# A change to a kernel

A Trainium2 kernel in raw Bass. Each change is traced through the code before it is run; then its result is given, and at the end why.

## The inputs

The reference program's inputs, by name, type and shape:

~~~text
x: float32 [4, 512, 512]
ctx_512: float32 [4, 512, 128]
L0_xattn_W_k: float32 [128, 128]
L0_xattn_b_k: float32 [128]
L0_xattn_ln_gamma: float32 [512]
L0_xattn_ln_beta: float32 [512]
L0_ffn_Wg: float32 [8, 512]
L0_ffn_W1: float32 [8, 352, 512]
L0_ffn_W2: float32 [8, 352, 512]
L0_ffn_W3: float32 [8, 512, 352]
~~~

## The kernel

This version passes the check below. Parts that the changes do not touch are left out, as marked.

~~~python
from contextlib import ExitStack
import numpy as np
import concourse.bass as bass
from concourse import mybir
ALU = mybir.AluOpType
ACT = mybir.ActivationFunctionType
F32, F16, BF16, I32, U32 = mybir.dt.float32, mybir.dt.float16, mybir.dt.bfloat16, mybir.dt.int32, mybir.dt.uint32
AX = mybir.AxisListType
P = 128
B, N, D = 4, 512, 512
C = 128
E, H = 8, 352
T = B * N
TPB = N // P
G = T // P
DC = D // P
HCH = [(0, 128), (128, 128), (256, 96)]
HC = len(HCH)
TOPK = 2
NT = (TOPK * T + E * (P - 1)) // P
NQ = NT + 1
ROW = D + 4
XEPS, SEPS = 1e-5, 1e-6
NTHR = T // P
W12N, W3N = DC * 2 * H, HC * D
WH = W12N // 2
EARLY = 2
XAHEAD = 6
W3_ORDER = (4, 5, 6, 7, 0, 1, 2, 3)
W3_LOAD_SLOT = (8, 10, 11, 12, 13, 14, 15, 16)
GROUPS = ((0, 4), (4, 4), (8, 4), (12, 3), (15, 1))
WARM_GATHER = 12
WARM_SLOT = 12
WARM_START = 48
NSCALE = 2.0 ** 10
WSCALE = 2.0 ** 15
def wait(eng, sem, value):
    if isinstance(value, int) and value <= 0:
        return
    eng.wait_ge(sem, value)
def build(nc, x, xT, ctxT, wkT, bk, gamma, beta, wgT, w12, w3, out):
    ctx = ExitStack()
    with ctx:
        def sb(name, shape, dt=F32):
            return ctx.enter_context(nc.sbuf_tensor(name, shape, dt))
        def sem(name):
            return ctx.enter_context(nc.semaphore(name))
        bank = [ctx.enter_context(nc.psum_tensor(f"bank{i}", [P, 512], F32)) for i in range(8)]
        n_table = nc.dram_tensor("n_table", [T, ROW], F32, kind="Internal").ap()
        Wp = sb("Wp", [P, (E + 1) * 2 * W12N], F16)
        W3 = sb("W3", [P, E * W3N])
        wst = [Wp[:, (e + 1) * 2 * W12N:(e + 2) * 2 * W12N].bitcast(F32) for e in range(E)]
        stage = sb("stage", [P, DC * N + T])
        w3p = [stage[:, o:o + W3N].bitcast(F16) for o in (0, DC * N)]
# ... lines 55 to 71 left out
        L_s = sb("L_s", [P, 2, N])
        x1_s = sb("x1_s", [P, 2, D])
        n_s = sb("n_s", [P, 2, D])
        n_t = [n_s[:, 0, :], n_s[:, 1, :], x1_s[:, 0, :], x1_s[:, 1, :]]
        nT_s = sb("nT_s", [P, 2, D])
# ... lines 77 to 84 left out
        half = sb("half", [P, 1])
# ... lines 86 to 90 left out
        ones = sb("ones", [P, P])
        guard = sb("guard", [P, E])
# ... lines 93 to 97 left out
        winv = sb("winv", [P, E])
        winvh = sb("winvh", [P, E])
        w3sq = sb("w3sq", [P, E])
        w3sum = sb("w3sum", [P, E])
        w3rs = sb("w3rs", [P, E])
        w3sc = sb("w3sc", [P, E])
        w3rec = sb("w3rec", [P, E])
        yinv = sb("yinv", [P, E])
        zero8 = sb("zero8", [P, E])
        ksum = sb("ksum", [P, 1])
        kneg = sb("kneg", [P, 1])
        msq = sb("msq", [P, TPB])
        bn = sb("bn", [P, 2, 6])
        mv = sb("mv", [P, 2, 2])
        va = sb("va", [P, 2])
# ... lines 113 to 156 left out
        ecol = sb("ecol", [P, NQ])
        ecoli = sb("ecoli", [P, NQ], I32)
        COLS = TPB * TOPK
        oh_r = xT_s[:, 0:P * COLS].bitcast(F16).rearrange("p (a r c) -> p a r c", r=P, c=COLS)
        oh_c = xT_s[:, P * COLS:2 * P * COLS].bitcast(F16).rearrange("p (a r c) -> p a r c", r=P, c=COLS)
        cmp_t = beta_s[:, 0:NQ * E].rearrange("p (t e) -> p t e", e=E)
        zrow = prod_s
        w3junk = [Wp[:, 0:W3N].bitcast(BF16), L_s[:, :, :].rearrange("p a n -> p (a n)")[:, 0:W3N // 2].bitcast(BF16)]
        ng = [ng_s[:, k, :] for k in range(3)]
        nTm = [v[:, :].bitcast(F16) for v in (kvg_s, kv_s)]
        act_a = [L_s[:, k, 0:H] for k in range(2)]
        hid = [x1_s[:, k, 0:H] for k in range(2)]
        hT = [n_s[:, k, 0:HC * P].bitcast(F16).rearrange("p (k c m) -> p k (c m)", k=2, m=P) for k in range(2)]
        ym = [oT_s[:, :], kvj_s[:, :, :].rearrange("p a n -> p (a n)")]
        wm = sb("wm", [P, 2])
        wsel = sb("wsel", [P, 2])
        wmul = sb("wmul", [P, 2])
        s_const = sem("s_const")
        s_key = sem("s_key")
        s_gam = sem("s_gam")
# ... lines 177 to 181 left out
        s_w3 = [sem(f"s_w3_{i}") for i in range(E)]
        s_wq, s_wqp, s_wsum, s_wmax, s_wrs, s_wsc, s_wrec, s_winv = [
            sem(n) for n in ("s_wq", "s_wqp", "s_wsum", "s_wmax", "s_wrs", "s_wsc", "s_wrec", "s_winv")]
        s_hi, s_lo = sem("s_hi"), sem("s_lo")
        s_w3q, s_w3qp, s_w3s, s_w3r, s_w3sc, s_w3rec, s_yinv, s_yt = [
            sem(n) for n in ("s_w3q", "s_w3qp", "s_w3s", "s_w3r", "s_w3sc", "s_w3rec", "s_yinv", "s_yt")]
        s_w3h, s_w3l = sem("s_w3h"), sem("s_w3l")
# ... lines 189 to 196 left out
        s_bn, s_mv, s_va, s_al, s_S, s_T, s_L, s_E, s_ei, s_x1 = [
            sem(n) for n in ("s_bn", "s_mv", "s_va", "s_al", "s_S", "s_T", "s_L", "s_E", "s_ei", "s_x1")]
        s_xn, s_sq, s_vd, s_vr, s_rs, s_n, s_nTp, s_nT, s_scp, s_sc, s_top, s_ti = [
            sem(n) for n in ("s_xn", "s_sq", "s_vd", "s_vr", "s_rs", "s_n", "s_nTp", "s_nT", "s_scp", "s_sc", "s_top", "s_ti")]
# ... lines 201 to 203 left out
                             "s_sel", "s_tabT", "s_gp", "s_et", "s_eoff", "s_esp", "s_jcol")]
        s_idx = sem("s_idx")
        s_ng = [sem(f"s_ng{i}") for i in range(3)]
        s_mTp, s_mT, s_ml, s_ap, s_a, s_bp, s_h, s_hTp, s_hT, s_hl, s_yp, s_y, s_ws, s_wm = [
            sem(n) for n in ("s_mTp", "s_mT", "s_ml", "s_ap", "s_a", "s_bp", "s_h", "s_hTp", "s_hT", "s_hl", "s_yp", "s_y", "s_ws", "s_wm")]
        s_sct = sem("s_sct")
        NCONST = 20
        def hold(eng, site, *waits):
            for s, v in waits:
                wait(eng, s, v)
            if all(isinstance(v, int) for _, v in waits):
                return
            if eng is nc.vector or eng.engine == nc.vector.engine:
                eng.memset(spare_v[:, site:site + 1], 0.0)
            else:
                eng.tensor_tensor(spare_p[0:1, site:site + 1], half[0:1, :], half[0:1, :], ALU.add)
        def lag(b, i, k):
            while k > i:
                b, i = b - 1, i + TPB
            return b, i - k
        def lead(b, i, k=1):
            return (b, i + k) if i + k < TPB else (b + 1, i + k - TPB)
        def real(b):
            return 0 <= b < B
        def body_slots(b):
            return [(b - 1, TPB - 1)] + [(b, i) for i in range(TPB - 1)]
        def batches(slot):
            for b in range(B + 2):
                for b_, i in body_slots(b)[:1 if b > B else TPB]:
                    slot(b_, i)
        def g_of(b, i):
            return b * TPB + i
        def score_bank(g):
            return bank[2 + g % 3] if g > G - TPB else bank[7]
        def ring_free(eng, q):
            eng.wait_ge(s_eoff, 3)
            eng.wait_ge(s_op, B)
            wait(eng, s_tab, min(q - 1, 2))
        def ybank(t):
            return bank[7] if t % 2 else bank[4]
        block = ctx.enter_context(nc.Block())
# ... lines 245 to 258 left out
            def load_w12(e):
                eng.dma_start(wst[e], w12[e]).then_inc(s_w[e], 16)
# ... lines 261 to 280 left out
            def router_store(b):
                eng.wait_ge(s_w2, b + 1)
                eng.wait_ge(s_wi, len(GROUPS) if b == B - 1 else b + 1)
                eng.dma_start(nrows[bass.ds(b * TPB, TPB), :, D:ROW].rearrange("g p k -> p g k"),
                              wrow[:, bass.ds(b * TPB, TPB), :]).then_inc(s_wst, 16)
# ... lines 286 to 291 left out
        def _(eng):
# ... lines 293 to 317 left out
            def scale(b, i):
                g, k = g_of(b, i), i % 2
                eng.wait_ge(s_va, g + 1)
                wait(eng, s_T, g - 1)
                eng.tensor_tensor(alpha[:, k:k + 1], va[:, k:k + 1], half[:, :], ALU.pow).then_inc(s_al, 1)
            def norm(b, i):
                g, k = g_of(b, i), i % 2
                eng.wait_ge(s_sq, g + 1)
                eng.tensor_tensor(vd[:, k:k + 1], ssq[:, k:k + 1], inv_d[:, :], ALU.mult).then_inc(s_vd, 1)
                eng.wait_ge(s_vd, g + 1)
                eng.tensor_tensor(vr[:, k:k + 1], vd[:, k:k + 1], eps_x[:, :], ALU.add).then_inc(s_vr, 1)
                eng.wait_ge(s_vr, g + 1)
                wait(eng, s_n, g - 1)
                eng.tensor_tensor(rstd[:, k:k + 1], vr[:, k:k + 1], half[:, :], ALU.pow).then_inc(s_rs, 1)
                hold(eng, 0, (s_rs, g + 1), (s_stn[g % 4], 16 * (g // 4)), (s_nTp, g - 3))
                eng.tensor_scalar(n_t[g % 4], x_s[g], xneg[:, k:k + 1], rstd[:, k:k + 1], ALU.add, ALU.mult).then_inc(s_n, 1)
            def gamma_keys(b):
                eng.wait_ge(s_kvc, b + 1)
                wait(eng, s_ngam, 2)
                wait(eng, s_S, TPB * b)
                eng.tensor_tensor(kvg_s[:, :], kv_s[:, :], gam_s[:, :], ALU.mult).then_inc(s_kvg, 1)
            def slot(b, i):
# ... lines 340 to 343 left out
                if n == 2 * E - 1:
                    eng.wait_ge(s_wmax, 1)
                    eng.tensor_tensor(wrs[:, :], wsum[:, :], half[:, 0:1].to_broadcast([P, E]), ALU.pow).then_inc(s_wrs, 1)
                b1, i1 = lag(b, i, 1)
                if real(b1):
# ... lines 349 to 361 left out
            def gather(t):
                if t >= NT:
                    return
                wait(eng, s_mTp, t - 2)
                wait(eng, s_wm, t - 2)
                eng.indirect_dma_start(out=ng[t % 3], out_offset=None, in_=n_table,
                                       in_offset=bass.IndirectOffsetOnAxis(ap=gidx[:, t:t + 1], axis=0)).then_inc(s_ng[t % 3], 16)
            gather(0)
            gather(1)
            gather(2)
            eng.wait_ge(s_w3s, 1)
            eng.tensor_tensor(w3rs[:, :], w3sum[:, :], half[:, 0:1].to_broadcast([P, E]), ALU.pow).then_inc(s_w3r, 1)
            for g in range(G):
                eng.wait_ge(s_xl[g], 32)
            eng.wait_ge(s_idx, 2)
            for t in range(NT):
                gather(t + 3)
                eng.wait_ge(s_y, t + 1)
                wait(eng, s_sct, 16 * t)
                eng.indirect_dma_start(out=out, out_offset=bass.IndirectOffsetOnAxis(ap=sidx[:, t:t + 1], axis=0),
                                       in_=ym[t % 2], in_offset=None, compute_op=ALU.add).then_inc(s_sct, 16)
        @block.scalar
        def _(eng):
            eng.wait_ge(s_const, 4)
            eng.activation(spare_a[:, 0:1], half[:, :], ACT.Exp)
            def kv_evac(b):
                eng.wait_ge(s_kvp, b + 1)
                wait(eng, s_kvg, b)
                wait(eng, s_kneg, b)
                eng.activation(kv_s[:, :], bank[0][:, :], ACT.Identity, bias=bk_s[:, 0:1], accum_out=ksum[:, 0:1]).then_inc(s_kv, 1)
            def kvj_evac(b):
                eng.wait_ge(s_kvjp, b + 1)
                wait(eng, s_op, b)
                eng.activation(kvj_s[:, :, :].rearrange("p a n -> p (a n)"), bank[1][:, :], ACT.Copy).then_inc(s_kvj, 1)
            def o_evac(b):
                eng.wait_ge(s_op, b + 1)
                wait(eng, s_S, TPB * b)
                wait(eng, s_prod, b)
                eng.activation(oT_s[:, :], bank[1][:, :], ACT.Copy).then_inc(s_o, 1)
            def scaled(b, i):
                g, k = g_of(b, i), i % 2
                eng.wait_ge(s_S, g + 1)
                eng.wait_ge(s_al, g + 1)
                wait(eng, s_x1, g - 1)
                eng.activation(L_s[:, k, :], bank[2 + g % 3][:, :], ACT.Copy, scale=alpha[:, k:k + 1]).then_inc(s_T, 1)
            def slot(b, i):
                n = TPB * (b + 1) + i - (TPB - 1)
# ... lines 409 to 411 left out
                if real(b3):
                    g = g_of(b3, i3)
                    eng.wait_ge(s_nTp, g + 1)
                    eng.wait_ge(s_scp, g + 1)
                    eng.activation(nT_s[:, i3 % 2, :], bank[6][:, :], ACT.Copy).then_inc(s_nT, 1)
                if i == 0 and real(b - 2):
                    router_exp(b - 2)
                if real(b):
# ... lines 420 to 422 left out
                    eng.activation(L_s[:, k, :], L_s[:, k, :], ACT.Exp, scale=-1.0, bias=lmin[:, k:k + 1],
                                   accum_out=esum[:, k:k + 1]).then_inc(s_E, 1)
                bn_, in_ = lead(b, i)
                if real(bn_):
# ... lines 427 to 430 left out
                if real(b1):
# ... lines 432 to 435 left out
                    eng.activation(junk[:, :], x_s[g], ACT.Square, bias=xneg[:, k:k + 1],
                                   accum_out=ssq[:, k:k + 1]).then_inc(s_sq, 1)
                if i == 3 and real(b + 2):
                    kv_evac(b + 2)
                if i == 0 and real(b + 1):
                    kvj_evac(b + 1)
                if n == 18:
                    w12_high(0, 0)
                    w12_high(0, 1)
                if n == 19:
                    w3_square(3)
            def w3_square(k):
                e = W3_ORDER[k]
                eng.wait_ge(s_w3[e], 16)
                wait(eng, s_w3q, k)
                if k == 0:
                    eng.wait_ge(s_wq, 2 * E)
                if k > 2:
                    eng.wait_ge(s_x1, G)
                eng.activation(w3junk[k > 2], W3[:, e * W3N:(e + 1) * W3N], ACT.Square, accum_out=w3sq[:, e:e + 1]).then_inc(s_w3q, 1)
            def router_exp(b):
                eng.wait_ge(s_dl, b + 1)
                cols = bass.ds(b * TPB, TPB)
                eng.activation(edl[:, cols], dlt[:, cols], ACT.Exp).then_inc(s_ed, 1)
            def squares(k, h):
                eng.wait_ge(s_w[k], 16)
                wait(eng, s_wq, 2 * k + h)
                eng.activation(wjunk, wst[k][:, h * WH:(h + 1) * WH], ACT.Square,
                               accum_out=wsq[:, k, h:h + 1]).then_inc(s_wq, 1)
            def w12_high(k, h):
                if k >= E:
                    return
                eng.wait_ge(s_wsc, 1)
                wait(eng, s_lo, 2 * k - 1)
                eng.activation(Wp[:, 2 * k * W12N + h * WH:2 * k * W12N + (h + 1) * WH], wst[k][:, h * WH:(h + 1) * WH],
                               ACT.Copy, scale=wscale[:, k:k + 1]).then_inc(s_hi, 1)
            def weight_loads(n):
                if n == 0 or (n % 2 == 1 and 3 + n // 2 < E):
                    e = 2 if n == 0 else 3 + n // 2
                    eng.dma_start(wst[e], w12[e]).then_inc(s_w[e], 16)
                if n in W3_LOAD_SLOT:
                    e = W3_ORDER[W3_LOAD_SLOT.index(n)]
                    if e < TPB:
                        for g in range(e * W3N // D, (e + 1) * W3N // D):
                            eng.wait_ge(s_xl[g], 32)
                        eng.wait_ge(s_n, (e + 1) * W3N // D)
                    eng.dma_start(W3[:, e * W3N:(e + 1) * W3N], w3[e]).then_inc(s_w3[e], 16)
            def weights(n):
                if n // 2 + 1 < E:
                    squares(n // 2 + 1, n % 2)
                if 2 * E - 3 < n < 2 * E + 1:
                    w3_square(n - 2 * E + 2)
            eng.wait_ge(s_key, 16 * 3)
            kv_evac(0)
            kvj_evac(0)
            o_evac(0)
            squares(0, 0)
            squares(0, 1)
            batches(slot)
            router_exp(B - 1)
            for k in range(4, E):
                w3_square(k)
            def mT_evac(t):
                if t < NT:
                    eng.wait_ge(s_mTp, t + 1)
                    wait(eng, s_bp, t - 1)
                    eng.activation(nTm[t % 2][:, 0:D], bank[5][:, :], ACT.Copy, scale=NSCALE).then_inc(s_mT, 1)
            def w3_high(t, e, c):
                if t < NT:
                    wait(eng, s_yp, t - 1)
                    eng.activation(w3p[t % 2][:, c * D:(c + 1) * D], W3[:, bass.ds(e * W3N + c * D, D)], ACT.Copy,
                                   scale=w3sc[:, bass.ds(e, 1)]).then_inc(s_w3h, 1)
            def tile(t):
                r, e = t % 2, None
                if t < NT:
                    e = eng.value_load(ecoli[0:1, t:t + 1], min_val=0, max_val=E - 1)
                    eng.wait_ge(s_ap, t + 1)
                    wait(eng, s_h, t - 1)
                    eng.activation(act_a[r], bank[r][:, 0:H], ACT.Silu, scale=winv[:, bass.ds(e, 1)]).then_inc(s_a, 1)
                if t > 0:
                    eng.wait_ge(s_hTp, t)
                    wait(eng, s_yp, t - 2)
                    eng.activation(hT[1 - r][:, 0, :], bank[6][:, 0:HC * P], ACT.Copy).then_inc(s_hT, 1)
                if t == 0:
                    mT_evac(1)
                w3_high(t, e, 0)
                w12_high(t + EARLY, 0)
                w3_high(t, e, 1)
                if t > 0:
                    mT_evac(t + 1)
                w3_high(t, e, 2)
                w12_high(t + EARLY, 1)
                if t > 0:
                    eng.wait_ge(s_yp, t)
                    eng.wait_ge(s_wm, t)
                    wait(eng, s_sct, 16 * (t - 2))
                    eng.activation(ym[1 - r], ybank(t - 1)[:, :], ACT.Copy, scale=wm[:, 1 - r:2 - r]).then_inc(s_y, 1)
            eng.wait_ge(s_et, 1)
            eng.wait_ge(s_tab, len(GROUPS))
            eng.wait_ge(s_winv, 2)
            for g in range(G - TPB, G):
                eng.wait_ge(s_xl[g], 32)
            mT_evac(0)
            w12_high(1, 0)
            w12_high(1, 1)
            eng.activation(spare_a[:, 1:2], half[:, :], ACT.Silu)
            eng.wait_ge(s_w3sc, 1)
            for t in range(NT + 1):
                tile(t)
        @block.vector
        def _(eng):
            def centre_keys(b):
                eng.wait_ge(s_kv, b + 1)
                eng.tensor_scalar(kneg[:, :], ksum[:, :], -1.0 / N, None, ALU.mult).then_inc(s_kneg, 1)
                eng.wait_ge(s_kneg, b + 1)
                eng.tensor_scalar(kv_s[:, :], kv_s[:, :], kneg[:, 0:1], None, ALU.add).then_inc(s_kvc, 1)
            def gram_copy(b):
                eng.wait_ge(s_Gp, b + 1)
                wait(eng, s_ogp, b)
                eng.tensor_scalar(G_s[:, :], bank[0][:, 0:C], 1.0 / N, None, ALU.mult).then_inc(s_G, 1)
            def square_in(b):
                eng.wait_ge(s_ogp, b + 1)
                eng.wait_ge(s_o, b + 1)
                wait(eng, s_mp, b)
                eng.tensor_tensor(prod_s[:, :], bank[0][:, :], oT_s[:, :], ALU.mult).then_inc(s_prod, 1)
            def mean_square(b):
                eng.wait_ge(s_mp, b + 1)
                eng.tensor_scalar(msq[:, :], bank[1][:, 0:TPB], N * SEPS * XEPS, None, ALU.add).then_inc(s_msq, 1)
            def x_stats(b, i):
                g, k = g_of(b, i), i % 2
                eng.wait_ge(s_xl[g], 16)
                eng.bn_stats(bn[:, k, :], x_s[g]).then_inc(s_bn, 1)
                hold(eng, 3, (s_bn, g + 1))
                eng.bn_aggr(mv[:, k, :], bn[:, k, :]).then_inc(s_mv, 1)
            def scale_in(b, i):
                g, k = g_of(b, i), i % 2
                eng.wait_ge(s_mv, g + 1)
                eng.wait_ge(s_msq, b + 1)
                wait(eng, s_al, g - 1)
                eng.tensor_scalar(va[:, k:k + 1], mv[:, k, 1:2], N * SEPS, msq[:, i:i + 1], ALU.mult, ALU.add).then_inc(s_va, 1)
            def classes(q):
                g0, m = GROUPS[q]
                i0 = g0 % TPB
                eng.wait_ge(s_ti, g0 + m + 1)
                eng.tensor_copy(wrow[:, g0:g0 + m, 2:4], topi[:, i0:i0 + m, 0:2]).then_inc(s_wi, 1)
                eng.wait_ge(s_wi, q + 1)
                eng.tensor_tensor(oh[:, g0:g0 + m, :, :], wrow[:, g0:g0 + m, 2:4, None].to_broadcast([P, m, TOPK, E]),
                                  iota[:, None, None, 0:E].to_broadcast([P, m, TOPK, E]), ALU.is_equal).then_inc(s_oh, 1)
            def class_sums(q):
                g0, m = GROUPS[q]
                eng.wait_ge(s_oh, q + 1)
                with nc.allow_low_precision(reason="whole numbers up to 32"):
                    eng.tensor_reduce(csum[:, q, :], oh[:, 0:g0 + m, :, :].rearrange("p g k e -> p e (g k)"), AX.X, ALU.add).then_inc(s_cs, 1)
            def router(b):
                cols = bass.ds(b * TPB, TPB)
                eng.wait_ge(s_ti, TPB * (b + 1) + 1)
                eng.tensor_tensor(dlt[:, cols], top[:, :, 1],
                                  top[:, :, 0], ALU.subtract).then_inc(s_dl, 1)
# ... lines 594 to 624 left out
            def router_weights(b):
                cols = bass.ds(b * TPB, TPB)
                eng.wait_ge(s_ed, b + 1)
                eng.tensor_scalar(wden[:, cols], edl[:, cols], 1.0, None, ALU.add).then_inc(s_wd, 1)
                eng.wait_ge(s_wd, b + 1)
                w1 = wrow[:, cols, 0:1].rearrange("p g a -> p (g a)")
                w2 = wrow[:, cols, 1:2].rearrange("p g a -> p (g a)")
                eng.reciprocal(w1, wden[:, cols]).then_inc(s_w1, 1)
                eng.wait_ge(s_w1, b + 1)
                eng.tensor_tensor(w2, edl[:, cols], w1, ALU.mult).then_inc(s_w2, 1)
            def weight_sums():
                eng.wait_ge(s_wqp, 1)
                eng.tensor_reduce(wsum[:, :], bank[7][:, E:3 * E].rearrange("p (e h) -> p e h", h=2), AX.X, ALU.add).then_inc(s_wsum, 1)
                eng.wait_ge(s_wsum, 1)
                eng.tensor_tensor(wsum[:, :], wsum[:, :], guard[:, :], ALU.max).then_inc(s_wmax, 1)
            def weight_scale():
                eng.wait_ge(s_wrs, 1)
                eng.tensor_scalar(wscale[:, :], wrs[:, :], WSCALE, None, ALU.mult).then_inc(s_wsc, 1)
                eng.tensor_scalar(winvh[:, :], wrs[:, :], 2.0 ** 7 / (WSCALE * NSCALE), None, ALU.mult).then_inc(s_winv, 1)
                eng.reciprocal(wrec[:, :], wrs[:, :]).then_inc(s_wrec, 1)
                eng.wait_ge(s_wrec, 1)
                eng.tensor_scalar(winv[:, :], wrec[:, :], 1.0 / (WSCALE * NSCALE), None, ALU.mult).then_inc(s_winv, 1)
            def w12_low(k, h):
                if k >= E:
                    return
                eng.wait_ge(s_hi, 2 * k + h + 1)
                wait(eng, s_lo, 2 * k)
                cols = slice(h * WH, (h + 1) * WH)
                high = Wp[:, 2 * k * W12N:(2 * k + 1) * W12N]
                low = Wp[:, (2 * k + 1) * W12N:(2 * k + 2) * W12N]
                eng.scalar_tensor_tensor(low[:, cols], wst[k][:, cols], wscale[:, k:k + 1], high[:, cols],
                                         ALU.mult, ALU.subtract).then_inc(s_lo, 1)
# ... lines 657 to 739 left out
            def then(ins):
                steps[0] += 1
                ins.then_inc(s_r, 1)
                eng.wait_ge(s_r, steps[0])
# ... lines 744 to 756 left out
            eng.tensor_scalar(sel[:, :], iota[:, 0:NQ], jcol[:, 0:1], qstart[:, 0:1], ALU.subtract, ALU.is_equal).then_inc(s_sel, 1)
            eng.wait_ge(s_tab, len(GROUPS))
            eng.tensor_copy(tabT[:, :], bank[5][:, 0:P]).then_inc(s_tabT, 1)
            eng.wait_ge(s_gp, 1)
            eng.tensor_scalar(gidx[:, :], bank[6][:, 0:NQ], -1.0, 0.0, ALU.add, ALU.max).then_inc(s_idx, 1)
            then(eng.tensor_scalar(tfree[:, 0:NQ], bank[6][:, 0:NQ], 0.0, dump1[:, 0:1], ALU.is_equal, ALU.mult))
            eng.scalar_tensor_tensor(sidx[:, :], bank[6][:, 0:NQ], -1.0, tfree[:, 0:NQ], ALU.add, ALU.add).then_inc(s_idx, 1)
            then(eng.tensor_tensor(cmp_t, iota[:, 0:NQ, None].to_broadcast([P, NQ, E]),
                                   tend[:, None, :].to_broadcast([P, NQ, E]), ALU.is_ge))
            then(eng.tensor_reduce(ecol[:, :], cmp_t, AX.X, ALU.add))
            then(eng.tensor_scalar(ecol[:, :], ecol[:, :], float(E - 1), None, ALU.min))
            eng.tensor_copy(ecoli[:, :], ecol[:, :]).then_inc(s_et, 1)
            def w3_sums():
                eng.wait_ge(s_w3qp, 1)
                eng.tensor_tensor(w3sum[:, :], bank[4][:, 0:E], guard[:, :], ALU.max).then_inc(s_w3s, 1)
            def w3_scale():
                eng.wait_ge(s_w3r, 1)
                eng.tensor_scalar(w3sc[:, :], w3rs[:, :], WSCALE, None, ALU.mult).then_inc(s_w3sc, 1)
                eng.reciprocal(w3rec[:, :], w3rs[:, :]).then_inc(s_w3rec, 1)
                eng.wait_ge(s_winv, 2)
                eng.scalar_tensor_tensor(yinv[:, :], winv[:, :], 2.0 ** 28, winv[:, :], ALU.mult, ALU.mult).then_inc(s_yt, 1)
                eng.wait_ge(s_yt, 1)
                eng.wait_ge(s_w3rec, 1)
                eng.tensor_tensor(yinv[:, :], yinv[:, :], w3rec[:, :], ALU.mult).then_inc(s_yinv, 1)
            def w3_low(t, e, c):
                r = t % 2
                eng.wait_ge(s_w3h, HC * t + c + 1)
                eng.scalar_tensor_tensor(w3p[r][:, W3N + c * D:W3N + (c + 1) * D], W3[:, bass.ds(e * W3N + c * D, D)],
                                         w3sc[:, bass.ds(e, 1)], w3p[r][:, c * D:(c + 1) * D], ALU.mult, ALU.subtract).then_inc(s_w3l, 1)
            def low_rows(t):
                if t < NT:
                    eng.wait_ge(s_mT, t + 1)
                    eng.scalar_tensor_tensor(nTm[t % 2][:, D:2 * D], bank[5][:, :], NSCALE, nTm[t % 2][:, 0:D], ALU.mult,
                                             ALU.subtract).then_inc(s_ml, 1)
            def tile(t):
                r = t % 2
                if t < NT:
                    e = eng.value_load(ecoli[0:1, t:t + 1], min_val=0, max_val=E - 1)
                    eng.wait_ge(s_ng[t % 3], 16 * (t // 3 + 1))
                    wait(eng, s_wm, t)
                    eng.tensor_scalar(wsel[:, :], ng[t % 3][:, D + 2:D + 4], ecol[:, t:t + 1], yinv[:, bass.ds(e, 1)],
                                      ALU.is_equal, ALU.mult).then_inc(s_ws, 1)
                    eng.wait_ge(s_ws, t + 1)
                    wait(eng, s_y, t - 1)
                    eng.tensor_tensor_reduce(wmul[:, :], wsel[:, :], ng[t % 3][:, D:D + 2], 1.0, 0.0, ALU.mult, ALU.add,
                                             wm[:, r:r + 1]).then_inc(s_wm, 1)
                if t > 0:
                    eng.wait_ge(s_hT, t)
                    eng.tensor_tensor(hT[1 - r][:, 1, :], bank[6][:, 0:HC * P], hT[1 - r][:, 0, :], ALU.subtract).then_inc(s_hl, 1)
                if t < NT:
                    w3_low(t, e, 0)
                    if t == 0:
                        low_rows(1)
                    eng.wait_ge(s_a, t + 1)
                    eng.wait_ge(s_bp, t + 1)
                    wait(eng, s_hTp, t - 1)
                    eng.scalar_tensor_tensor(hid[r], bank[2 + r][:, 0:H], winvh[:, bass.ds(e, 1)], act_a[r], ALU.mult, ALU.mult).then_inc(s_h, 1)
                    w12_low(t + EARLY, 0)
                    if t > 0:
                        low_rows(t + 1)
                    w3_low(t, e, 1)
                    w3_low(t, e, 2)
                    w12_low(t + EARLY, 1)
            eng.wait_ge(s_et, 1)
            w12_low(0, 0)
            w12_low(0, 1)
            low_rows(0)
            w3_sums()
            w12_low(1, 0)
            w3_scale()
            w12_low(1, 1)
            eng.wait_ge(s_yinv, 1)
            for t in range(NT + 1):
                tile(t)
        @block.tensor
        def _(eng):
            tabled = []
            def warm(moving, times, home=5):
                for _ in range(times):
                    eng.matmul(bank[home][:, P:P + moving.shape[-1]], ones16[:, :], moving, start=home != 5 or not tabled, stop=True,
                               skip_group_check=True)
            def rank(q):
# ... lines 839 to 855 left out
                for k in range(TOPK):
                    mm = eng.matmul(bank[0][:, 0:m * E], below[:, :], oh[:, g0:g0 + m, k, :], start=False, stop=(k == TOPK - 1))
                mm.then_inc(s_rank, 1)
            def counts():
                eng.wait_ge(s_msq, B)
                eng.wait_ge(s_cs, len(GROUPS) - 1)
                eng.wait_ge(s_oh, len(GROUPS))
                eng.matmul(bank[1][:, 0:E], ones16[:, :], csum[:, len(GROUPS) - 2, :], start=True, stop=False)
                for k in range(TOPK):
                    mm = eng.matmul(bank[1][:, 0:E], ones16[:, :], oh[:, G - 1, k, :], start=False, stop=(k == TOPK - 1))
                mm.then_inc(s_cntp, 1)
            def table(q):
                g0, m = GROUPS[q]
                i0, a = g0 % TPB * TOPK, g0 // TPB % 2
                eng.wait_ge(s_ohc, q + 1)
                eng.wait_ge(s_ohr, q + 1)
                for c in range(m * TOPK):
                    mm = eng.matmul(bank[5][:, 0:P], oh_c[:, a, :, i0 + c], oh_r[:, a, :, i0 + c], start=(q == 0 and c == 0),
                                    stop=(q == len(GROUPS) - 1 and c == m * TOPK - 1), skip_group_check=True)
                tabled.append(q)
                mm.then_inc(s_tab, 1)
            def keys(b):
                wait(eng, s_prod, b)
                eng.matmul(bank[0][:, :], wk_s[:, :], ctx_s[:, bass.ds(b * N, N)], start=True, stop=True).then_inc(s_kvp, 1)
            def turn_keys(b):
                eng.wait_ge(s_kvc, b + 1)
                wait(eng, s_msq, b)
                for c in range(TPB):
                    mm = eng.transpose(bank[1][:, c * C:(c + 1) * C], kv_s[:, c * P:(c + 1) * P], ident[:, :])
                mm.then_inc(s_kvjp, 1)
            def gram(b):
                if b == B - 1:
                    eng.wait_ge(s_pick, 1)
                eng.wait_ge(s_kvj, b + 1)
                eng.wait_ge(s_kv, b + 1)
                for c in range(TPB):
                    mm = eng.matmul(bank[0][:, 0:C], kvj_s[:, c, :], kvj_s[:, c, :], start=(c == 0), stop=(c == TPB - 1))
                mm.then_inc(s_Gp, 1)
            def outs(b):
                eng.wait_ge(s_xT, 16 * (b + 1))
                eng.wait_ge(s_kvj, b + 1)
                for c in range(DC):
                    mm = eng.matmul(bank[1][:, :], kvj_s[:, c, :], xT_s[:, c * N:(c + 1) * N], start=(c == 0), stop=(c == DC - 1))
                mm.then_inc(s_op, 1)
            def gram_outs(b):
                eng.wait_ge(s_G, b + 1)
                eng.wait_ge(s_o, b + 1)
                eng.matmul(bank[0][:, :], G_s[:, :], oT_s[:, :], start=True, stop=True).then_inc(s_ogp, 1)
            def squares(b):
                eng.wait_ge(s_prod, b + 1)
                for i in range(TPB):
                    mm = eng.matmul(bank[1][:, i:i + 1], prod_s[:, i * P:(i + 1) * P], ones[:, 0:1], start=True, stop=True)
                mm.then_inc(s_mp, 1)
            def sims(b, i):
                g = g_of(b, i)
                eng.wait_ge(s_o, b + 1)
                eng.wait_ge(s_kvg, b + 1)
                wait(eng, s_T, g - 2)
                eng.matmul(bank[2 + g % 3][:, :], oT_s[:, i * P:(i + 1) * P], kvg_s[:, :], start=True, stop=True).then_inc(s_S, 1)
            def turn_n(b, i):
                if real(b):
                    g, k = g_of(b, i), i % 2
                    eng.wait_ge(s_n, g + 1)
                    wait(eng, s_nT, g)
                    for c in range(DC):
                        mm = eng.transpose(bank[6][:, c * P:(c + 1) * P], n_t[g % 4][:, c * P:(c + 1) * P], ident[:, :])
                    mm.then_inc(s_nTp, 1)
            def weight_norms(n):
                wait(eng, s_sc, n - 4)
                eng.wait_ge(s_wq, 2 * E)
                eng.matmul(bank[7][:, E:3 * E], ones[:, :], wsq[:, :, :].rearrange("p e h -> p (e h)"), start=True, stop=True).then_inc(s_wqp, 1)
            def router(b, i):
                g = g_of(b, i)
                eng.wait_ge(s_nT, g + 1)
                if score_bank(g) is bank[7]:
                    eng.wait_ge(s_sc, g + 1)
                else:
                    eng.wait_ge(s_T, G)
                for c in range(DC):
                    mm = eng.matmul(score_bank(g)[:, 0:E], nT_s[:, i % 2, c * P:(c + 1) * P], wg_s[:, c, :], start=(c == 0), stop=(c == DC - 1))
                mm.then_inc(s_scp, 1)
# ... lines 937 to 1002 left out
            eng.wait_ge(s_tabT, 1)
            eng.matmul(bank[6][:, 0:NQ], tabT[:, :], sel[:, :], start=True, stop=True).then_inc(s_gp, 1)
            warm(oh[:, :, :, :].rearrange("p g k e -> p (g k e)"), WARM_GATHER, 7)
            def turn_rows(t):
                if t < NT:
                    eng.wait_ge(s_ng[t % 3], 16 * (t // 3 + 1))
                    wait(eng, s_ml, t)
                    for c in range(DC):
                        mm = eng.transpose(bank[5][:, c * P:(c + 1) * P], ng[t % 3][:, c * P:(c + 1) * P], ident[:, :])
                    mm.then_inc(s_mTp, 1)
            def up(e, which, r):
                for c in range(DC):
                    n_high, n_low = [nTm[r][:, k * D + c * P:k * D + (c + 1) * P] for k in range(2)]
                    w_high, w_low = [Wp[:, bass.ds(e * (2 * W12N) + (k * W12N + (2 * c + which) * H), H)] for k in range(2)]
                    for k, (n_, w_) in enumerate(((n_high, w_high), (n_high, w_low), (n_low, w_high))):
                        mm = eng.matmul(bank[2 * which + r][:, 0:H], n_, w_, start=(c == 0 and k == 0),
                                        stop=(c == DC - 1 and k == 2))
                return mm
            def tile(t):
                r = t % 2
                if t < NT:
                    e = eng.value_load(ecoli[0:1, t:t + 1], min_val=0, max_val=E - 1)
                    eng.wait_ge(s_ml, t + 1)
                    if t < E:
                        eng.wait_ge(s_lo, 2 * t + 2)
                    wait(eng, s_a, t - 1)
                    up(e, 0, r).then_inc(s_ap, 1)
                if t == 0:
                    turn_rows(1)
                if t > 0:
                    eng.wait_ge(s_h, t)
                    wait(eng, s_hl, t - 1)
                    for c, (h0, n) in enumerate(HCH):
                        mm = eng.transpose(bank[6][0:n, c * P:(c + 1) * P], hid[1 - r][:, h0:h0 + n], ident[:, :])
                    mm.then_inc(s_hTp, 1)
                if t < NT:
                    wait(eng, s_h, t - 1)
                    up(e, 1, r).then_inc(s_bp, 1)
                if t > 0:
                    turn_rows(t + 1)
                    eng.wait_ge(s_w3l, HC * t)
                    eng.wait_ge(s_hl, t)
                    wait(eng, s_y, t - 2)
                    for c, (h0, n) in enumerate(HCH):
                        h_high, h_low = [hT[1 - r][0:n, k, c * P:(c + 1) * P] for k in range(2)]
                        w_high, w_low = [w3p[1 - r][0:n, k * W3N + c * D:k * W3N + (c + 1) * D] for k in range(2)]
                        for k, (h_, w_) in enumerate(((h_high, w_high), (h_low, w_high), (h_high, w_low))):
                            mm = eng.matmul(ybank(t - 1)[:, :], h_, w_, start=(c == 0 and k == 0),
                                            stop=(c == HC - 1 and k == 2))
                    mm.then_inc(s_yp, 1)
            eng.wait_ge(s_et, 1)
            eng.wait_ge(s_idx, 2)
            turn_rows(0)
            eng.wait_ge(s_w3q, E)
            eng.matmul(bank[4][:, 0:E], ones[:, :], w3sq[:, :], start=True, stop=True).then_inc(s_w3qp, 1)
            for t in range(NT + 1):
                tile(t)
def kernel(x, ctx_512, L0_xattn_W_k, L0_xattn_b_k, L0_xattn_ln_gamma, L0_xattn_ln_beta, L0_ffn_Wg, L0_ffn_W1, L0_ffn_W2, L0_ffn_W3):
    import concourse.bacc as bacc
    from concourse.bass_utils import run_bass_kernel_spmd
    def chunks(a):
        return np.ascontiguousarray(a.reshape(-1, P, a.shape[-1]).transpose(1, 0, 2))
    x = np.asarray(x)
    w1, w2, w3 = np.asarray(L0_ffn_W1), np.asarray(L0_ffn_W2), np.asarray(L0_ffn_W3)
    w12 = np.stack([w1.transpose(0, 2, 1), w2.transpose(0, 2, 1)], axis=2)
    w3t = w3.transpose(0, 2, 1)
    arrays = {
        "x": np.ascontiguousarray(x.reshape(T, D)),
        "xT": np.stack([chunks(x[b].T).reshape(P, DC * N) for b in range(B)]),
        "ctxT": np.ascontiguousarray(np.asarray(ctx_512).reshape(T, C).T),
        "wkT": np.ascontiguousarray(np.asarray(L0_xattn_W_k).T),
        "bk": np.asarray(L0_xattn_b_k).reshape(P, 1),
        "gamma": np.asarray(L0_xattn_ln_gamma).reshape(1, N),
        "beta": np.asarray(L0_xattn_ln_beta).reshape(1, N),
        "wgT": chunks(np.asarray(L0_ffn_Wg).T),
        "w12": np.stack([chunks(w12[e].reshape(D, 2 * H)).reshape(P, DC * 2 * H) for e in range(E)]),
        "w3": np.stack([chunks(np.concatenate([w3t[e], np.zeros((HC * P - H, D), w3t.dtype)])).reshape(P, W3N) for e in range(E)]),
    }
    nc = bacc.Bacc("TRN2", target_bir_lowering=False, num_devices=1, dynamic_dma_scratch_size=8192)
    aps = [nc.dram_tensor(f"in_{k}", v.shape, F32, kind="ExternalInput").ap() for k, v in arrays.items()]
    out = nc.dram_tensor("out_0", [T + P, D], F32, kind="ExternalOutput").ap()
    build(nc, *aps, out)
    r = run_bass_kernel_spmd(nc, [{f"in_{k}": v for k, v in arrays.items()}], core_ids=[0])
    return r.results[0]["out_0"][:T].reshape(B, N, D)
~~~

## The check

Each version is built for the chip and then run in the instruction-level simulator with its race detector on. The run must end, and the outputs must be finite and agree with the reference within bounds. A version can fail by a data race, a semaphore race, a deadlock, NaN or inf, wrong values, a read of memory that it has not written, or a refusal by the build. The simulator fills memory that was never written with NaN and refuses most reads of bytes that still belong to an earlier tile. The race detector takes semaphore waits and drains, with what follows from them, as order. Queue order serves between TensorE's matmuls and transposes, except in the row-tile case below; on another engine it does not order a compute instruction's write after an earlier compute instruction's read, whatever the distance. It also counts as data races, when nothing orders them, two engines on one PSUM bank and 32-partition quadrant, reads included; two matmuls from different row tiles of one tiling mode into one bank and quadrant; and two Pool instructions in which different Q7 cores both read or both write the same 16 partitions, the cores being counted from each operand's start partition. A wait on an engine's compute instruction covers its earlier compute instructions. Most reads of SBUF or PSUM bytes last written under another tensor's name are refused, padding included.

## Change 1, to the kernel above

~~~diff
--- before.py
+++ after.py
@@ -25,9 +25,11 @@
 W12N, W3N = DC * 2 * H, HC * D
 WH = W12N // 2
 EARLY = 2
+PLAIN = E
 XAHEAD = 6
 W3_ORDER = (4, 5, 6, 7, 0, 1, 2, 3)
 W3_LOAD_SLOT = (8, 10, 11, 12, 13, 14, 15, 16)
+W3_SQUARES = ((0,), (1,), (2,), (3,), (4,), (5, 6), (7,))
 GROUPS = ((0, 4), (4, 4), (8, 4), (12, 3), (15, 1))
 WARM_GATHER = 12
 WARM_SLOT = 12
@@ -103,6 +105,7 @@
         w3sc = sb("w3sc", [P, E])
         w3rec = sb("w3rec", [P, E])
         yinv = sb("yinv", [P, E])
+        yraw = sb("yraw", [P, E])
         zero8 = sb("zero8", [P, E])
         ksum = sb("ksum", [P, 1])
         kneg = sb("kneg", [P, 1])
@@ -161,12 +164,13 @@
         oh_c = xT_s[:, P * COLS:2 * P * COLS].bitcast(F16).rearrange("p (a r c) -> p a r c", r=P, c=COLS)
         cmp_t = beta_s[:, 0:NQ * E].rearrange("p (t e) -> p t e", e=E)
         zrow = prod_s
-        w3junk = [Wp[:, 0:W3N].bitcast(BF16), L_s[:, :, :].rearrange("p a n -> p (a n)")[:, 0:W3N // 2].bitcast(BF16)]
+        w3junk = nT_s[:, :, :].rearrange("p a n -> p (a n)")[:, 0:W3N // 2].bitcast(BF16)
         ng = [ng_s[:, k, :] for k in range(3)]
         nTm = [v[:, :].bitcast(F16) for v in (kvg_s, kv_s)]
         act_a = [L_s[:, k, 0:H] for k in range(2)]
         hid = [x1_s[:, k, 0:H] for k in range(2)]
         hT = [n_s[:, k, 0:HC * P].bitcast(F16).rearrange("p (k c m) -> p k (c m)", k=2, m=P) for k in range(2)]
+        hTf = [n_s[:, k, 0:HC * P] for k in range(2)]
         ym = [oT_s[:, :], kvj_s[:, :, :].rearrange("p a n -> p (a n)")]
         wm = sb("wm", [P, 2])
         wsel = sb("wsel", [P, 2])
@@ -207,6 +211,7 @@
         s_mTp, s_mT, s_ml, s_ap, s_a, s_bp, s_h, s_hTp, s_hT, s_hl, s_yp, s_y, s_ws, s_wm = [
             sem(n) for n in ("s_mTp", "s_mT", "s_ml", "s_ap", "s_a", "s_bp", "s_h", "s_hTp", "s_hT", "s_hl", "s_yp", "s_y", "s_ws", "s_wm")]
         s_sct = sem("s_sct")
+        s_yraw = sem("s_yraw")
         NCONST = 20
         def hold(eng, site, *waits):
             for s, v in waits:
@@ -369,13 +374,14 @@
             gather(0)
             gather(1)
             gather(2)
-            eng.wait_ge(s_w3s, 1)
-            eng.tensor_tensor(w3rs[:, :], w3sum[:, :], half[:, 0:1].to_broadcast([P, E]), ALU.pow).then_inc(s_w3r, 1)
             for g in range(G):
                 eng.wait_ge(s_xl[g], 32)
             eng.wait_ge(s_idx, 2)
             for t in range(NT):
                 gather(t + 3)
+                if t == PLAIN - 2:
+                    eng.wait_ge(s_w3s, 1)
+                    eng.tensor_tensor(w3rs[:, :], w3sum[:, :], half[:, 0:1].to_broadcast([P, E]), ALU.pow).then_inc(s_w3r, 1)
                 eng.wait_ge(s_y, t + 1)
                 wait(eng, s_sct, 16 * t)
                 eng.indirect_dma_start(out=out, out_offset=bass.IndirectOffsetOnAxis(ap=sidx[:, t:t + 1], axis=0),
@@ -442,17 +448,11 @@
                 if n == 18:
                     w12_high(0, 0)
                     w12_high(0, 1)
-                if n == 19:
-                    w3_square(3)
             def w3_square(k):
                 e = W3_ORDER[k]
                 eng.wait_ge(s_w3[e], 16)
                 wait(eng, s_w3q, k)
-                if k == 0:
-                    eng.wait_ge(s_wq, 2 * E)
-                if k > 2:
-                    eng.wait_ge(s_x1, G)
-                eng.activation(w3junk[k > 2], W3[:, e * W3N:(e + 1) * W3N], ACT.Square, accum_out=w3sq[:, e:e + 1]).then_inc(s_w3q, 1)
+                eng.activation(w3junk, W3[:, e * W3N:(e + 1) * W3N], ACT.Square, accum_out=w3sq[:, e:e + 1]).then_inc(s_w3q, 1)
             def router_exp(b):
                 eng.wait_ge(s_dl, b + 1)
                 cols = bass.ds(b * TPB, TPB)
@@ -483,8 +483,6 @@
             def weights(n):
                 if n // 2 + 1 < E:
                     squares(n // 2 + 1, n % 2)
-                if 2 * E - 3 < n < 2 * E + 1:
-                    w3_square(n - 2 * E + 2)
             eng.wait_ge(s_key, 16 * 3)
             kv_evac(0)
             kvj_evac(0)
@@ -493,15 +491,13 @@
             squares(0, 1)
             batches(slot)
             router_exp(B - 1)
-            for k in range(4, E):
-                w3_square(k)
             def mT_evac(t):
                 if t < NT:
                     eng.wait_ge(s_mTp, t + 1)
                     wait(eng, s_bp, t - 1)
                     eng.activation(nTm[t % 2][:, 0:D], bank[5][:, :], ACT.Copy, scale=NSCALE).then_inc(s_mT, 1)
             def w3_high(t, e, c):
-                if t < NT:
+                if PLAIN <= t < NT:
                     wait(eng, s_yp, t - 1)
                     eng.activation(w3p[t % 2][:, c * D:(c + 1) * D], W3[:, bass.ds(e * W3N + c * D, D)], ACT.Copy,
                                    scale=w3sc[:, bass.ds(e, 1)]).then_inc(s_w3h, 1)
@@ -515,9 +511,11 @@
                 if t > 0:
                     eng.wait_ge(s_hTp, t)
                     wait(eng, s_yp, t - 2)
-                    eng.activation(hT[1 - r][:, 0, :], bank[6][:, 0:HC * P], ACT.Copy).then_inc(s_hT, 1)
+                    eng.activation(hTf[1 - r] if t <= PLAIN else hT[1 - r][:, 0, :], bank[6][:, 0:HC * P], ACT.Copy).then_inc(s_hT, 1)
                 if t == 0:
                     mT_evac(1)
+                if t == PLAIN:
+                    eng.wait_ge(s_w3sc, 1)
                 w3_high(t, e, 0)
                 w12_high(t + EARLY, 0)
                 w3_high(t, e, 1)
@@ -525,6 +523,8 @@
                     mT_evac(t + 1)
                 w3_high(t, e, 2)
                 w12_high(t + EARLY, 1)
+                for k in W3_SQUARES[t] if t < len(W3_SQUARES) else ():
+                    w3_square(k)
                 if t > 0:
                     eng.wait_ge(s_yp, t)
                     eng.wait_ge(s_wm, t)
@@ -539,7 +539,7 @@
             w12_high(1, 0)
             w12_high(1, 1)
             eng.activation(spare_a[:, 1:2], half[:, :], ACT.Silu)
-            eng.wait_ge(s_w3sc, 1)
+            eng.wait_ge(s_ti, G + 1)
             for t in range(NT + 1):
                 tile(t)
         @block.vector
@@ -768,19 +768,21 @@
             eng.tensor_copy(ecoli[:, :], ecol[:, :]).then_inc(s_et, 1)
             def w3_sums():
                 eng.wait_ge(s_w3qp, 1)
-                eng.tensor_tensor(w3sum[:, :], bank[4][:, 0:E], guard[:, :], ALU.max).then_inc(s_w3s, 1)
+                eng.tensor_tensor(w3sum[:, :], bank[6][:, HC * P:HC * P + E], guard[:, :], ALU.max).then_inc(s_w3s, 1)
+            def raw_scale():
+                eng.wait_ge(s_winv, 2)
+                eng.scalar_tensor_tensor(yraw[:, :], winv[:, :], 2.0 ** 43, winv[:, :], ALU.mult, ALU.mult).then_inc(s_yraw, 1)
             def w3_scale():
                 eng.wait_ge(s_w3r, 1)
                 eng.tensor_scalar(w3sc[:, :], w3rs[:, :], WSCALE, None, ALU.mult).then_inc(s_w3sc, 1)
                 eng.reciprocal(w3rec[:, :], w3rs[:, :]).then_inc(s_w3rec, 1)
-                eng.wait_ge(s_winv, 2)
-                eng.scalar_tensor_tensor(yinv[:, :], winv[:, :], 2.0 ** 28, winv[:, :], ALU.mult, ALU.mult).then_inc(s_yt, 1)
-                eng.wait_ge(s_yt, 1)
                 eng.wait_ge(s_w3rec, 1)
-                eng.tensor_tensor(yinv[:, :], yinv[:, :], w3rec[:, :], ALU.mult).then_inc(s_yinv, 1)
+                eng.scalar_tensor_tensor(yinv[:, :], yraw[:, :], 2.0 ** -15, w3rec[:, :], ALU.mult, ALU.mult).then_inc(s_yinv, 1)
             def w3_low(t, e, c):
                 r = t % 2
-                eng.wait_ge(s_w3h, HC * t + c + 1)
+                if t < PLAIN:
+                    return
+                eng.wait_ge(s_w3h, HC * (t - PLAIN) + c + 1)
                 eng.scalar_tensor_tensor(w3p[r][:, W3N + c * D:W3N + (c + 1) * D], W3[:, bass.ds(e * W3N + c * D, D)],
                                          w3sc[:, bass.ds(e, 1)], w3p[r][:, c * D:(c + 1) * D], ALU.mult, ALU.subtract).then_inc(s_w3l, 1)
             def low_rows(t):
@@ -794,13 +796,16 @@
                     e = eng.value_load(ecoli[0:1, t:t + 1], min_val=0, max_val=E - 1)
                     eng.wait_ge(s_ng[t % 3], 16 * (t // 3 + 1))
                     wait(eng, s_wm, t)
-                    eng.tensor_scalar(wsel[:, :], ng[t % 3][:, D + 2:D + 4], ecol[:, t:t + 1], yinv[:, bass.ds(e, 1)],
+                    if t == PLAIN:
+                        w3_scale()
+                        eng.wait_ge(s_yinv, 1)
+                    eng.tensor_scalar(wsel[:, :], ng[t % 3][:, D + 2:D + 4], ecol[:, t:t + 1], (yraw if t < PLAIN else yinv)[:, bass.ds(e, 1)],
                                       ALU.is_equal, ALU.mult).then_inc(s_ws, 1)
                     eng.wait_ge(s_ws, t + 1)
                     wait(eng, s_y, t - 1)
                     eng.tensor_tensor_reduce(wmul[:, :], wsel[:, :], ng[t % 3][:, D:D + 2], 1.0, 0.0, ALU.mult, ALU.add,
                                              wm[:, r:r + 1]).then_inc(s_wm, 1)
-                if t > 0:
+                if t > PLAIN:
                     eng.wait_ge(s_hT, t)
                     eng.tensor_tensor(hT[1 - r][:, 1, :], bank[6][:, 0:HC * P], hT[1 - r][:, 0, :], ALU.subtract).then_inc(s_hl, 1)
                 if t < NT:
@@ -817,15 +822,16 @@
                     w3_low(t, e, 1)
                     w3_low(t, e, 2)
                     w12_low(t + EARLY, 1)
+                    if t == PLAIN - 1:
+                        w3_sums()
             eng.wait_ge(s_et, 1)
             w12_low(0, 0)
             w12_low(0, 1)
             low_rows(0)
-            w3_sums()
+            raw_scale()
             w12_low(1, 0)
-            w3_scale()
             w12_low(1, 1)
-            eng.wait_ge(s_yinv, 1)
+            eng.wait_ge(s_yraw, 1)
             for t in range(NT + 1):
                 tile(t)
         @block.tensor
@@ -1018,8 +1024,26 @@
                         mm = eng.matmul(bank[2 * which + r][:, 0:H], n_, w_, start=(c == 0 and k == 0),
                                         stop=(c == DC - 1 and k == 2))
                 return mm
-            def tile(t):
+            def down(t, e):
                 r = t % 2
+                if t < PLAIN:
+                    eng.wait_ge(s_hT, t + 1)
+                    wait(eng, s_y, t - 1)
+                    for c, (h0, n) in enumerate(HCH):
+                        mm = eng.matmul(ybank(t)[:, :], hTf[r][0:n, c * P:(c + 1) * P], W3[0:n, bass.ds(e * W3N + c * D, D)], start=(c == 0),
+                                        stop=(c == HC - 1))
+                    return mm
+                eng.wait_ge(s_w3l, HC * (t - PLAIN + 1))
+                eng.wait_ge(s_hl, t - PLAIN + 1)
+                wait(eng, s_y, t - 1)
+                for c, (h0, n) in enumerate(HCH):
+                    h_high, h_low = [hT[r][0:n, k, c * P:(c + 1) * P] for k in range(2)]
+                    w_high, w_low = [w3p[r][0:n, k * W3N + c * D:k * W3N + (c + 1) * D] for k in range(2)]
+                    for k, (h_, w_) in enumerate(((h_high, w_high), (h_low, w_high), (h_high, w_low))):
+                        mm = eng.matmul(ybank(t)[:, :], h_, w_, start=(c == 0 and k == 0), stop=(c == HC - 1 and k == 2))
+                return mm
+            def tile(t, before):
+                r, e = t % 2, None
                 if t < NT:
                     e = eng.value_load(ecoli[0:1, t:t + 1], min_val=0, max_val=E - 1)
                     eng.wait_ge(s_ml, t + 1)
@@ -1031,7 +1055,12 @@
                     turn_rows(1)
                 if t > 0:
                     eng.wait_ge(s_h, t)
-                    wait(eng, s_hl, t - 1)
+                    wait(eng, s_hT, t - 1)
+                    wait(eng, s_hl, t - 1 - PLAIN)
+                    if t == PLAIN - 1:
+                        eng.wait_ge(s_w3q, E)
+                        eng.matmul(bank[6][:, HC * P:HC * P + E], ones[:, :], w3sq[:, :], start=True, stop=True,
+                                   skip_group_check=True).then_inc(s_w3qp, 1)
                     for c, (h0, n) in enumerate(HCH):
                         mm = eng.transpose(bank[6][0:n, c * P:(c + 1) * P], hid[1 - r][:, h0:h0 + n], ident[:, :])
                     mm.then_inc(s_hTp, 1)
@@ -1040,23 +1069,16 @@
                     up(e, 1, r).then_inc(s_bp, 1)
                 if t > 0:
                     turn_rows(t + 1)
-                    eng.wait_ge(s_w3l, HC * t)
-                    eng.wait_ge(s_hl, t)
-                    wait(eng, s_y, t - 2)
-                    for c, (h0, n) in enumerate(HCH):
-                        h_high, h_low = [hT[1 - r][0:n, k, c * P:(c + 1) * P] for k in range(2)]
-                        w_high, w_low = [w3p[1 - r][0:n, k * W3N + c * D:k * W3N + (c + 1) * D] for k in range(2)]
-                        for k, (h_, w_) in enumerate(((h_high, w_high), (h_low, w_high), (h_high, w_low))):
-                            mm = eng.matmul(ybank(t - 1)[:, :], h_, w_, start=(c == 0 and k == 0),
-                                            stop=(c == HC - 1 and k == 2))
-                    mm.then_inc(s_yp, 1)
+                    down(t - 1, before).then_inc(s_yp, 1)
+                return e
             eng.wait_ge(s_et, 1)
             eng.wait_ge(s_idx, 2)
             turn_rows(0)
-            eng.wait_ge(s_w3q, E)
-            eng.matmul(bank[4][:, 0:E], ones[:, :], w3sq[:, :], start=True, stop=True).then_inc(s_w3qp, 1)
+            for i in range(E):
+                eng.wait_ge(s_w3[i], 16)
+            e = None
             for t in range(NT + 1):
-                tile(t)
+                e = tile(t, e)
 def kernel(x, ctx_512, L0_xattn_W_k, L0_xattn_b_k, L0_xattn_ln_gamma, L0_xattn_ln_beta, L0_ffn_Wg, L0_ffn_W1, L0_ffn_W2, L0_ffn_W3):
     import concourse.bacc as bacc
     from concourse.bass_utils import run_bass_kernel_spmd
~~~

### Trace

1. The diff in order.
- Constants: `PLAIN = E` = 8 and `W3_SQUARES`, 8 entries spread over tiles 0..6.
- New `yraw` [128, 8] and semaphore `s_yraw`. `w3junk` moves from `Wp`/`L_s` to `nT_s`. `hTf` is an fp32 view of `n_s`.
- Pool: the `pow` into `w3rs` moves to loop trip t = 6.
- ScalarE: the squares leave the slots and go into tiles 0..6; `w3_high` runs only for t >= 8; hT evacuation is fp32 for t <= 8; `s_w3sc` is awaited at tile 8; `s_ti` >= 17 is awaited before the tiles.
- VectorE: `w3_sums` reads bank 6 columns 384:392 at the end of tile 7; `raw_scale` is new; `w3_scale` moves to tile 8; the low halves start at tile 8.
- TensorE: `down` has a plain fp32 branch; the column-sum matmul goes to bank 6 in tile 7; `s_w3[i]` waits are added; the transposes wait on `s_hT` and on `s_hl` less 8.

2. `w3junk` on `nT_s`. It holds 768 fp32 words = 1536 bf16, inside the 1024 words of `nT_s`. Its last readers are the router matmuls. Could a square overwrite rows that are still being read? `eng.wait_ge(s_ti, G + 1)` precedes all tiles, and VectorE's `router` uses the same count, 17, for its last batch. The top-k behind `s_ti` is in left-out lines, but by its use in `router` it follows the scores. The old waits went with the old junk buffers: `s_wq` (`Wp` region) and `s_x1` (`L_s`). `act_a` still writes `L_s`, after the softmax and norm chain that leads to the last score. Nothing is found here.

3. Squares and counts. Tiles 0..4 do k = 0..4, tile 5 does 5 and 6, tile 6 does 7, so `s_w3q` reaches 8 in ScalarE tile 6. TensorE waits for 8 in tile 7. Does ScalarE tile 6 need TensorE tile 7? Its waits before the square are `s_ap` 7, `s_hTp` 6 and `s_mTp` 8, all raised by TensorE tile 6 or earlier. There is no cycle.

4. Pool at t = 6 issues gather 9, then waits for `s_w3s`, raised at the end of VectorE tile 7. VectorE tile 7 needs gather 7 (issued at t = 4), `s_y` 6, and `s_mT` 9 through `low_rows(8)`. `s_mT` 9 needs `turn_rows(8)`, whose gather 8 was issued at t = 5. ScalarE tile 7 needs `s_sct` 80, scatters 0..4. Everything is reachable, so Pool is released. At tile 8 VectorE waits for `s_w3r` and ScalarE for `s_w3sc`; both follow. No deadlock.

5. Scales. The old `yinv` was winv² · 2^28 · w3rec, with weights multiplied by w3rs · 2^15. Unscaled weights need winv² · 2^43, which is `yraw`; `yinv` from `yraw` · 2^-15 · w3rec equals the old value. At tile 7 `yraw` is selected and `down(7)` is plain; at tile 8 both switch. `raw_scale` precedes the first read, closed by `s_yraw` 1.

6. Plain operands. `hTf` and `W3` are both fp32. ScalarE tile t writes `hTf[1 - r]`, waiting `s_yp` t-2, which covers `down(t-3)`, the last user of that slot. Tile 8 still writes fp32, read by `down(7)`; tile 9 writes the halves for `down(8)`. `down(8)` waits `s_w3l` 3 and `s_hl` 1: counts agree with `w3_high` starting at 0 for tile 8. `W3` arrivals are covered by the `s_w3[i]` waits. Banks 4 and 7 are reused after `s_y`.

7. Bank 6 now has a second user. In TensorE tile 7:
`wait(eng, s_hT, t - 1)` is 6, covering ScalarE's read of the previous transposes; the 8-column matmul follows, then the three transposes into columns 0:384, then `s_hTp` 7, then `up(e, 1, r)` raising `s_bp` 8. The start flag clears bits over the bank, per the Trainium skill's PSUM page, but transposes overwrite and nothing accumulates across. The sums' data stay.

8. Does VectorE's read in `w3_sums` collide with the tile 7 transposes? `w3_sums` stands after the `hid` write, which waited `s_bp` 8; that increment comes after the transposes, so these are ordered. Does it collide with ScalarE's hT evacuation in tile 7, a read of the same bank? `low_rows(8)` in VectorE tile 7 waited `s_mT` 9, which ScalarE raises after that evacuation. Ordered too.

9. Does it collide with the TensorE transposes of tile 8? VectorE tile 7 in order: `hid` raises `s_h` 8; `w12_low(9)` returns; `low_rows(8)` raises `s_ml` 9; `w3_low` returns for t < 8; then `w3_sums` reads bank 6 and raises `s_w3s` 1. TensorE between that point and its tile 8 transposes:
- end of tile 7: `turn_rows(8)` waits gather 8 and `s_ml` 8; `down(6)` waits `s_hT` 7 and `s_y` 5;
- tile 8: `s_ml` 9, `s_a` 7;
- before the transposes: `s_h` 8, `s_hT` 7, and `s_hl` of -1, which `wait` skips.
`s_ml` 9 and `s_h` 8 are both raised before `w3_sums`, so neither covers it.

10. Is there an indirect path? `s_w3s` is awaited only by Pool at t = 6, after gather 9 was issued. What Pool does afterwards is scatter 6, gather 10 and `s_w3r`. ScalarE needs `s_w3sc` only in tile 8, after its Silu and hT evacuation. TensorE's waits above name `s_a` 7, `s_hT` 7 and `s_y` 5, all from ScalarE tile 7 or earlier, and none of these depends on Pool past `s_w3s`: ScalarE tile 7 asks for `s_sct` 80 only. Gather 8 left in trip 5. No path exists.

11. So VectorE's read of bank 6 (all four quadrants, columns 384:392) and TensorE's write of bank 6 (columns 0:384) in tile 8 are unordered. The columns differ, but the PSUM page says disjoint columns of one bank and quadrant still collide. The twelve-chunk `up` in between takes time but gives no order. The `s_hl` wait, which would formerly have tied TensorE to later VectorE work, is inactive at tile 8.

12. Remaining places: `w3sum` is read by the Pool `pow` after `s_w3s`; `w3rs` by VectorE after `s_w3r`; `wsel` keeps its waits. The left-out columns do not touch the tile loop.

13. Weighing: no deadlock, no wrong scale, no unwritten read appears. The one fault is the missing order between `w3_sums` and the tile 8 transposes on bank 6, present on every schedule as an absent dependency. The forecast is a data race, a PSUM bank conflict, reported at tile 8.

Verdict before the run: it fails with a data race (chance of passing: 9 in 100).

### Result

The version failed with a data race.

~~~text
PsumBankConflict: PSUM bank conflict (core 0): PE WRITE(bank6) and the earlier DVE READ(bank6) both use PSUM bank 6, partitions 0-31, and nothing orders them: the earlier instruction is DVE instruction #364 and engine PE is only synchronized with DVE instructions through #363.
Prior Instruction I-4010 : DVE TensorTensor wait:S[s_w3qp]>=1 out=[dt.float32@w3sum_set:[[8, 128], [1, 8]]] in=[dt.float32@bank6_set+384:[[512, 128], [1, 8]], dt.float32@guard_set:[[8, 128], [1, 8]]] op=AluOpType.max  update:S[s_w3s]++1
Current Instruction I-7910 :  PE Matmult wait:S[s_hT]>=7 out=[dt.float32@bank6_set:[[512, 128], [1, 128]]] in=[dt.float32@ident_set:[[128, 128], [1, 128]], dt.float32@x1_s_set+512:[[1024, 128], [1, 128]]] start_tensor_calc=True stop_tensor_calc=True is_transpose=True tile_size=(128, 128) tile_position=(0, 0) 
~~~

## Trying a fix

Step 11 found this fault: DVE instruction #364, raising `s_w3s`, is the bank 6 read in `w3_sums`. PE is ordered only through #363 before its tile 8 transpose, shown waiting on `s_hT` 7. That transpose must wait for `s_w3s` 1.

~~~diff
--- before.py
+++ after.py
@@ -1058,4 +1058,6 @@
                     wait(eng, s_hT, t - 1)
                     wait(eng, s_hl, t - 1 - PLAIN)
+                    if t == PLAIN:
+                        eng.wait_ge(s_w3s, 1)
                     if t == PLAIN - 1:
                         eng.wait_ge(s_w3q, E)
~~~

The wait puts every tile 8 transpose after the sums' read, and ScalarE's next read of bank 6 follows through `s_hTp` 8. VectorE tile 7 needs nothing from TensorE tile 8: `s_bp` 8, `s_mT` 9 and `s_w3qp` 1 all come from tile 7 work, so no cycle arises. The count stays at one. A second fault in the moved squares or the dropped `s_x1` wait could still show; the left-out lines make that the main risk. Chance of passing: 87 in 100.

The patched version passed the check.

The run confirms that `eng.wait_ge(s_w3s, 1)` in TensorE tile 8 orders the pair and adds no deadlock, though the patched version was not run on a chip. The patch cures the fault and keeps the whole change. It gives up only the overlap of `w3_sums()` with the bank 6 transposes of tile 8 and the TensorE work behind them. The run does not bear out the forecast's fear: the check found no second fault, neither in the moved squares nor from the dropped `s_x1` wait.

## Why change 1 failed

The deciding rule is in the check and the Trainium skill's PSUM page: two engines on one bank and quadrant conflict when nothing orders them, disjoint columns included. The page reports error 1004 and wrong reads on a chip when they overlap. Here twelve `up` matmuls stand between TensorE's wait for `s_ml` 9 and its transposes, so harm depends on timing; it was not run on a chip.

Before the change the sums lay in bank 4. `w3_low` followed `w3_sums()` on VectorE, so `s_w3l` ordered the first bank 4 output after the read.

The trace in hindsight. Steps 9 to 11 decided it. Step 11 has two false phrases. "twelve-chunk `up`": it has four chunks and twelve matmuls. The `s_hl` wait "would formerly have tied TensorE to later VectorE work": the old value at t = 8 was 7, raised in VectorE tile 7 before `s_h` 8, so it would not have covered `w3_sums()` either. Step 3's list of waits omits, among others, `s_h` 5, `s_yp` 4 and `s_bp` 6; its conclusion holds. Step 2, on what raises `s_ti`, and step 12, on the left-out columns, rest on unseen lines. The patched version shows that the check accepts `nT_s` as junk and the new scales.

To carry over. When a small PSUM result moves into a bank that a pipelined loop rewrites, look for an order, by a wait on an increment of the read itself, of a later compute instruction or of an explicit drain on its engine, or by a chain of waits through other engines, that puts another engine's next access to that bank and quadrant after the read. Increments raised earlier in the reader's same trip do not cover it, and disjoint columns do not help.
